# A change to a kernel

A Trainium2 kernel in raw Bass. Each change is traced through the code before it is run; then its result is given, and at the end why.

## The inputs

From the reference program:

~~~python
kernel_name = 'mk_adj_resnorm_d4_adj_256_e5f05c'
~~~

The reference program's inputs, by name, type and shape:

~~~text
x: float32 [128, 64, 256]
adj: float32 [64, 64]
L0_gnn_W1: float32 [256, 128]
L0_gnn_b1: float32 [128]
L0_gnn_W2: float32 [128, 256]
L0_gnn_b2: float32 [256]
L1_gnn_W1: float32 [512, 256]
L1_gnn_b1: float32 [512]
L1_gnn_g1: float32 [512]
L1_gnn_be1: float32 [512]
L1_gnn_W2: float32 [256, 512]
L1_gnn_b2: float32 [256]
L1_gnn_g2: float32 [256]
L1_gnn_be2: float32 [256]
L2_gnn_W_lin: float32 [256, 256]
L2_gnn_W_val: float32 [256, 256]
L2_gnn_a: float32 [4, 64]
L2_gnn_W_out: float32 [256, 256]
L2_gnn_src: int32 [512]
L2_gnn_dst: int32 [512]
L3_gnn_Wg0: float32 [256, 256]
L3_gnn_bg0: float32 [256]
L3_gnn_Wg1: float32 [256, 256]
L3_gnn_bg1: float32 [256]
L3_gnn_Wih: float32 [4, 1024, 256]
L3_gnn_Whh: float32 [4, 1024, 256]
L3_gnn_bih: float32 [4, 1024]
L3_gnn_bhh: float32 [4, 1024]
~~~

## The kernel

This version passes the check below. Parts that the changes do not touch are left out, as marked.

~~~python
from contextlib import ExitStack, contextmanager
import concourse.bass as bass
from concourse import mybir
F32 = mybir.dt.float32
BF16 = mybir.dt.bfloat16
F16 = mybir.dt.float16
I32 = mybir.dt.int32
ALU = mybir.AluOpType
ACT = mybir.ActivationFunctionType
AX = mybir.AxisListType.X
P = 128
# ... lines 12 to 17 stand in the diff
ROOT2 = 2.0 ** 0.5
class Chain:
    def __init__(self, eng, sem, entries):
        self.eng, self.sem, self.entries, self.n, self.turns = eng, sem, entries, 0, 0
    def go(self, ins):
        ins.then_inc(self.sem, 1)
        self.n += 1
    def link(self, ins):
        self.go(ins)
        self.eng.wait_ge(self.sem, self.turns + self.n)
    @contextmanager
    def loop(self, count, per_turn, start=0):
        at, outer = self.n, self.turns
        self.eng.sem_inc(self.entries, 1)
        with self.eng.Fori(start, start + count) as i:
            self.turns = outer + (i - start) * per_turn
            yield i
            assert self.n - at == per_turn, (self.n - at, per_turn)
        self.n, self.turns = at + count * per_turn, outer
TABLES = dict(eye=N, not_eye=N, below=N, first=N, from_first=N, tie=N, sub=N, sup=N, same=LEVELS * N,
              last=LEVELS * N, head=LEVELS * N, headcol=LEVELS)
def table_slices():
    at, out = 0, {}
    for name, w in TABLES.items():
        out[name] = (at, at + w)
        at += w
    return out, at
def constant_tables():
    import numpy as np
    p = np.arange(N)[:, None]
    c = np.arange(N)[None, :]
    parts = dict(eye=p == c, not_eye=p != c, below=p > c + 1, first=p == c + 1, from_first=p > c,
                 tie=(c - p) * TIE, sub=c == p - 1, sup=c == p + 1)
    parts["same"] = np.concatenate([p // (2 << l) == c // (2 << l) for l in range(LEVELS)], 1)
    parts["last"] = np.concatenate([(c % (2 << l) == (1 << l) - 1) + 0 * p for l in range(LEVELS)], 1)
    parts["head"] = np.concatenate([(c % (2 << l) == (1 << l)) + 0 * p for l in range(LEVELS)], 1)
    parts["headcol"] = np.concatenate([p % (2 << l) == (1 << l) for l in range(LEVELS)], 1)
    return np.concatenate([parts[k].astype(np.float32) for k in TABLES], 1)
class Mem:
    def __init__(self, nc, ctx):
        self.nc, self.ctx = nc, ctx
        self.previous_signals, self.previous_sems = ExitStack(), []
        self.ps = ctx.enter_context(nc.psum_tensor("ps", [P, 8 * 512], F32))
    def sb(self, name, shape, dt=F32):
        return self.ctx.enter_context(self.nc.sbuf_tensor(name, shape, dt))
    def sem(self, name):
        return self.ctx.enter_context(self.nc.semaphore(name))
def clear_previous(m, pool):
    for s in m.previous_sems:
        pool.sem_clear(s)
def scope(nc, m, ctx):
    held, signals = [], ExitStack()
    def sb(name, shape, dt=F32):
        return ctx.enter_context(nc.sbuf_tensor(name, shape, dt))
    def sem(name):
        held.append(signals.enter_context(nc.semaphore(name)))
        return held[-1]
    def clear():
        with nc.Block() as block:
            @block.gpsimd
            def _(pool):
                for s in held:
                    pool.sem_clear(s)
    def leave():
        m.previous_signals.close()
        m.previous_signals, m.previous_sems = signals, held
    sem.clear, sem.leave = clear, leave
    return sb, sem
def second_layer(m):
    return ("l1_w1", m.l1_w1, m.scales[:, 1:2]), ("l1_w2", m.l1_w2, m.scales[:, 2:3])
def spectral_basis(nc, m, io):
    with ExitStack() as ctx:
        sb, sem = scope(nc, m, ctx)
        at, width = table_slices()
        tab = sb("tab", [N, width])
        T = {k: tab[:, a:b] for k, (a, b) in at.items()}
        eye = T["eye"]
        adj2 = sb("adj2", [N, 2, N])
        ones = sb("ones", [N, P])
        mat = sb("mat", [N, 3 * N])
# ... lines 98 to 112 left out
        ps = m.ps
# ... lines 114 to 117 left out
        dve_step = sem("eig_dve_step")
# ... lines 119 to 151 left out
        with nc.Block() as block:
            @block.sync
            def _(sp):
# ... lines 155 to 170 left out
            def _(pool):
# ... lines 172 to 180 left out
                first, w = m.first, m.weights
# ... lines 182 to 218 left out
            def _(act):
# ... lines 220 to 238 left out
                first = m.first
                act.activation(absolute[:, 0:P], m.bd_hat[:, :], ACT.Abs)
                act.activation(absolute[:, P:2 * P], m.bd_adj[:, :], ACT.Abs)
                act.activation(squares[:, 0, :], m.first["l3_w0"].rearrange("p k m -> p (k m)"), ACT.Square)
                act.activation(squares[:, 1, :], m.first["l3_w1"].rearrange("p k m -> p (k m)"), ACT.Square)\
                    .then_inc(squares_in, 1)
                values = [first[k].rearrange("p k m -> p (k m)") for k in ("l1_w1", "l1_w2")]
                values += [m.weights["l1_g"][:, 0:4], m.weights["l1_be"][:, 0:4], first["l3_b0"], first["l3_b1"]]
                values += [first[k].rearrange("p k m -> p (k m)") for k in ("l2_wq", "l2_wv", "l2_wo", "l2_heads")]
# ... lines 248 to 251 left out
                for l in range(LEVELS):
# ... lines 253 to 257 left out
                    if l == 4:
                        act.wait_ge(scales_in, 1)
                        for name, halves, scale in second_layer(m):
                            act.activation(halves[:, 0, :, :], m.first[name], ACT.Copy, scale=scale)
# ... lines 262 to 266 left out
                    act.activation(c(59), c(58), ACT.Sqrt).then_inc(sq2_out, 1)
                    act.wait_ge(sq2_in, l * 2 + 2)
                    act.activation(c(59), c(58), ACT.Sqrt).then_inc(sq2_out, 1)
            @block.tensor
            def _(pe):
                pe.wait_ge(tables_in, 16)
                pe.wait_ge(turn_in, 1)
                pe.matmul(ps[:, 0:N], dup[:, 0:P], eye, start=True, stop=True)
                pe.matmul(ps[:, 512:512 + N], dup[:, P:2 * P], eye, start=True, stop=True).then_inc(turn_out, 1)
                def q_update(k):
                    pe.wait_ge(q_row_in, k + 1)
                    pe.matmul(ps[0:N, 2560:2560 + N], row_scaled[k % 2][:, :], row_q[:, :], start=True, stop=True)\
                        .then_inc(q_update_out, 1)
                def q_product(k):
                    pe.wait_ge(q_in, k + 1)
                    pe.matmul(ps[0:1, 1536:1536 + N], vecs[:, k:k + 1], mat[:, N:2 * N], start=True, stop=True)\
                        .then_inc(q_v_out, 1)
                def update(k):
                    scaled = row_scaled[k % 2]
                    pe.matmul(ps[0:N, 2048:2048 + N], scaled[:, :], row_u[:, :], start=True, stop=False)
                    pe.matmul(ps[0:N, 2048:2048 + N], row_u[:, :], scaled[:, :], start=False, stop=True)\
                        .then_inc(update_out, 1)
                def next_column(k):
                    scaled, column = row_scaled[k % 2], slice(k + 1, k + 2)
                    pe.matmul(ps[0:N, 3584:3585], scaled[:, :], row_u[:, column], start=True, stop=False)
                    pe.matmul(ps[0:N, 3584:3585], row_u[:, :], scaled[:, column], start=False, stop=True)\
                        .then_inc(column_out, 1)
                for k in range(reflectors):
                    pe.wait_ge(tail_in, k + 1)
                    pe.matmul(ps[0:N, 3072:3074], tails[:, k, 0:1].broadcast_to([N, N]), tails[:, k, :],
                              start=True, stop=True).then_inc(pair_out, 1)
                    pe.matmul(ps[0:1, 512:512 + N], tails[:, k, 0:1], eye, start=True, stop=True).then_inc(x_row_out, 1)
                    if k:
                        update(k - 1)
                    pe.wait_ge(a_in, k + 1)
                    pe.wait_ge(v_in, k + 1)
                    pe.matmul(ps[0:1, 1024:1024 + N], vecs[:, k:k + 1], mat[:, turned(k)], start=True, stop=True)\
                        .then_inc(a_v_out, 1)
                    if k:
                        q_product(k - 1)
                    pe.wait_ge(scaled_in, k + 1)
                    pe.wait_ge(rows_in, k + 1)
                    next_column(k)
                    if k:
                        q_update(k - 1)
                update(reflectors - 1)
                q_product(reflectors - 1)
                q_update(reflectors - 1)
                pe.wait_ge(turn_in, 2)
                pe.matmul(ps[0:N, 0:N], ones[:, 0:N], signs[:, :], start=True, stop=True)
                for l in range(LEVELS):
                    mm = pe.matmul(ps[0:N, 512 + l:513 + l], T["same"][:, l * N:(l + 1) * N], heads[:, l:l + 1],
                                   start=True, stop=True)
                mm.then_inc(turn_out, 1)
                def over_rows(l):
                    bank = ps[:, 3584:4096]
                    if l == 0:
                        pe.wait_ge(bd_zero, 5)
                        pe.wait_ge(squares_in, 11)
                        for j in range(2):
                            for k in range(2):
                                mm = pe.matmul(bank[:, j * D:(j + 1) * D], all_ones[:, :], squares[:, j, k * D:(k + 1) * D],
                                               start=k == 0, stop=k == 1)
                    else:
                        pe.wait_ge(found_in, 1)
                        pe.matmul(bank[:, 0:2 * P], all_ones[:, :], absolute[:, :], start=True, stop=True)
                        mm = pe.matmul(bank[:, 2 * P:2 * P + 10], all_ones[:, :], sums[:, :], start=True, stop=True)
                    mm.then_inc(over_rows_out, 1)
                def project(g):
                    if g == 0:
                        pe.wait_ge(found_in, 2)
                    if g:
                        pe.wait_ge(xw_in, g)
                    q = g * G // 16
                    if g * G % 16 == 0:
                        pe.wait_ge(xt_in[q % 2], 16 * (q // 2 + 1))
                    for t in range(G):
                        row = (g * G % 16 + t) * P
                        for k in range(2):
                            mm = pe.matmul(ps[:, 3584 + t * P:3584 + (t + 1) * P], xt[q % 2][:, k, row:row + P],
# ... lines 347 to 360 stand in the diff
                    pe.wait_ge(z_in, l + 1)
                    pe.matmul(ps[0:N, 1536:1536 + N], ones[:, 0:N], spread[:, 4 * N:5 * N], start=True, stop=True)\
                        .then_inc(z_out, 1)
                    if l < 2:
# ... lines 365 to 375 stand in the diff
                pe.wait_ge(turn_in, 3)
                pe.matmul(ps[0:N, 0:N], vt[:, :], eye, start=True, stop=True).then_inc(turn_out, 1)
                pe.wait_ge(turn_in, 4)
                pe.matmul(ps[:, 512:512 + N], dup[:, 0:P], big[0][:, :], start=True, stop=True)
                pe.matmul(ps[:, 1024:1024 + N], dup[:, P:2 * P], mat[:, N:2 * N], start=True, stop=True)\
                    .then_inc(turn_out, 1)
            @block.vector
            def _(dve):
                ch = Chain(dve, dve_step, dve_turns)
                link, go = ch.link, ch.go
                tt, ts, stt = dve.tensor_tensor, dve.tensor_scalar, dve.scalar_tensor_tensor
                A = mat[:, 0:N]
                dve.wait_ge(tables_in, 16)
                dve.wait_ge(adj_in, 32)
                link(dve.memset(ones[:, :], 1.0))
                link(dve.memset(col[:, :], 0.0))
                link(dve.tensor_reduce(c(0), adj2[:, :, :], mybir.AxisListType.XY, ALU.add))
                link(tt(big[0][:, :], adj2[:, 0, :], eye, ALU.mult))
                link(dve.tensor_reduce(c(1), big[0][:, :], AX, ALU.add))
                link(tt(c(2), c(0), c(1), ALU.subtract))
                link(ts(c(3), c(2), 1.0, None, ALU.add))
                link(dve.tensor_copy(c(0), c(2)))
                link(ts(c(1), c(2), 0.0, None, ALU.is_gt))
                ts(c(2), c(2), 1e-30, None, ALU.max).then_inc(sqrt_in, 1)
                dve.wait_ge(sqrt_out, 1)
                link(dve.reciprocal(c(4, 2), c(4, 2)))
                link(tt(c(4), c(4), c(1), ALU.mult))
                link(tt(big[1][:, :], adj2[:, 0, :], adj2[:, 1, :], ALU.add))
                link(ts(big[2][:, :], eye, c(0), None, ALU.mult))
                link(stt(big[1][:, :], big[1][:, :], -0.5, big[2][:, :], ALU.mult, ALU.add))
                link(tt(big[3][:, :], adj2[:, 0, :], eye, ALU.add))
                for h in range(2):
                    link(ts(dup[:, h * N:(h + 1) * N], big[1][:, :], c(4), None, ALU.mult))
                link(ts(dup[:, P:P + N], big[3][:, :], c(5), None, ALU.mult))
                dve.tensor_copy(dup[:, P + N:2 * P], dup[:, P:P + N]).then_inc(turn_in, 1)
                dve.wait_ge(turn_out, 1)
                link(ts(A, ps[0:N, 0:N], c(4), None, ALU.mult))
                link(dve.tensor_copy(mat[:, N:2 * N], eye))
                dve.wait_ge(bd_zero, 4)
                link(ts(m.bd_hat[0:N, 0:N], ps[0:N, 512:512 + N], c(5), None, ALU.mult))
                link(dve.tensor_copy(m.root_deg2[0:N, :], c(5)))
                link(dve.tensor_copy(m.root_deg2[N:P, :], c(5)))
                link(ts(m.bd_hat[N:P, N:P], ps[N:P, 512:512 + N], m.root_deg2[N:P, :], None, ALU.mult))
                square, alpha = ps[0:N, 3072:3073], ps[0:N, 3073:3074]
                half_sign, some, least, signed, size, gamma, inverse, minus = (c(i) for i in range(17, 25))
                go(ts(twice[:, :], T["first"][:, 0:reflectors], 2.0, None, ALU.mult))
                link(dve.tensor_copy(tails[:, :, 1], T["first"][:, 0:reflectors]))
                def reflect(k):
                    e_k, mask = T["first"][:, k:k + 1], T["from_first"][:, k:k + 1]
                    update = ps[0:N, 2048:2048 + N]
                    if k == 0:
                        tt(tails[:, k, 0:1], A[:, k:k + 1], mask, ALU.mult).then_inc(tail_in, 1)
                        dve.sem_inc(a_in, 1)
                        dve.sem_inc(q_in, 1)
                    else:
                        dve.wait_ge(column_out, k)
                        before = mat[:, turned(k - 1)]
                        stt(tails[:, k, 0:1], ps[0:N, 3584:3585], before[:, k:k + 1], mask, ALU.add, ALU.mult)\
                            .then_inc(tail_in, 1)
                    if k > 1:
                        q_done(k - 2)
                    dve.wait_ge(tail_in, k + 1)
                    dve.wait_ge(sqrt_out, k + 2)
                    go(ts(half_sign, alpha, 0.0, -0.5, ALU.is_ge, ALU.add))
                    sign_at = ch.n
                    go(stt(signed, alpha, 0.0, twice[:, k:k + 1], ALU.is_ge, ALU.mult))
                    go(stt(opposite[:, :], e_k, c(7), tails[:, k, 0:1], ALU.mult, ALU.subtract))
                    opposite_at = ch.n
                    dve.wait_ge(dve_step, sign_at)
                    go(ts(size, alpha, half_sign, 2.0, ALU.mult, ALU.mult))
                    go(ts(least, square, 1e-30, None, ALU.max))
                    least_at = ch.n
                    dve.wait_ge(dve_step, opposite_at)
                    stt(vecs[:, k:k + 1], signed, c(7), opposite[:, :], ALU.mult, ALU.subtract).then_inc(v_in, 1)
                    go(ts(some, square, 1e-28, None, ALU.is_gt))
                    dve.wait_ge(dve_step, least_at)
                    go(stt(gamma, size, c(7), least, ALU.mult, ALU.add))
                    gamma_at = ch.n
                    if k:
                        dve.wait_ge(update_out, k)
# ... lines 456 to 522 left out
                def merge(l):
# ... lines 524 to 602 left out
                    for _ in range(NEWTON):
# ... lines 604 to 689 left out
class LayerNorm:
    def __init__(self, nc, m, sb, sem, tag):
        self.nc, self.m = nc, m
        self.var, self.root, self.corr = (sb(f"{tag}_{k}", [P, TILES]) for k in ("var", "root", "corr"))
        self.var_in, self.root_out, self.scales_in = (sem(f"{tag}_{k}") for k in ("var_in", "root_out", "scales_in"))
# ... lines 695 to 709 left out
def load_weights(m, io, sp):
    for k, v in (*m.first.items(), *m.weights.items()):
# ... lines 712 to 786 left out
        before = len([k for k in range(1, n) if k % self.SLOTS == n % self.SLOTS])
# ... lines 788 to 799 left out
def two_products(nc, m, io):
    ps, heads = m.ps, 2
# ... lines 802 to 804 left out
    with ExitStack() as ctx:
# ... lines 806 to 809 left out
        both = [sb(f"l3_both{s}", [P, 2 * GR]) for s in range(2)]
# ... lines 811 to 826 left out
        with nc.Block() as block:
            @block.gpsimd
            def _(pool):
# ... lines 830 to 837 left out
            def _(sp):
# ... lines 839 to 843 left out
            def _(pe):
# ... lines 845 to 895 left out
            def _(act):
# ... lines 897 to 927 left out
            def _(dve):
# ... lines 929 to 971 left out
def spectral_filter(nc, m):
    ps, w = m.ps, m.first
# ... lines 974 to 976 left out
    with ExitStack() as ctx:
# ... lines 978 to 983 left out
        with nc.Block() as block:
            @block.gpsimd
            def _(pool):
                clear_previous(m, pool)
            @block.tensor
            def _(pe):
# ... lines 990 to 1021 left out
            def _(act):
# ... lines 1023 to 1028 left out
            def _(dve):
                for name, halves, scale in second_layer(m):
                    dve.scalar_tensor_tensor(halves[:, 1, :, :], m.first[name], scale, halves[:, 0, :, :],
# ... lines 1032 to 1064 left out
def batch_normed(nc, m):
    ps, w = m.ps, m.weights
# ... lines 1067 to 1071 left out
    with ExitStack() as ctx:
# ... lines 1073 to 1101 left out
        with nc.Block() as block:
            @block.gpsimd
            def _(pool):
# ... lines 1105 to 1110 left out
            def _(pe):
# ... lines 1112 to 1162 left out
            def _(act):
# ... lines 1164 to 1210 left out
            def _(dve):
# ... lines 1212 to 1291 left out
BT = TILES // BLOCKS
# ... lines 1293 to 1296 left out
def graph_attention(nc, m, io):
    ps, eye, X = m.ps, m.weights["eye"], m.X
    def bank(k, n=1):
# ... lines 1300 to 1302 left out
    with ExitStack() as ctx:
# ... lines 1304 to 1370 left out
        with nc.Block() as block:
            @block.sync
            def _(sp):
# ... lines 1374 to 1388 left out
            def _(pool):
# ... lines 1390 to 1398 left out
            def _(pe):
# ... lines 1400 to 1459 left out
                def idle_products(n):
                    for _ in range(n):
# ... lines 1462 to 1508 left out
                for q in range(BLOCKS):
                    first, after = q * BT, (q + 1) * BT
                    if q:
                        pe.wait_ge(added, first)
                    for t in range(BT):
                        if t + 1 < BT:
                            queries_values(first + t + 1)
# ... lines 1516 to 1523 left out
                        if t:
                            scores(first + t - 1)
                        if t + 2 < BT:
                            turn(first + t + 2)
                        gathers(first + t)
# ... lines 1529 to 1573 left out
                    sums(first)
                    for t in range(1, BT):
                        sums(first + t)
                        output(first + t - 1)
# ... lines 1578 to 1582 left out
            def _(act):
# ... lines 1584 to 1624 left out
                for q in range(BLOCKS):
                    first, after = q * BT, (q + 1) * BT
                    for t in range(BT):
                        if t + 1 < BT:
                            keep_values(first + t + 1)
                        if t + 2 < BT:
                            keep_turned_x(first + t + 2)
                        clip_sums(first + t)
                        if t + 3 < BT:
                            norm(first + t + 3)
# ... lines 1635 to 1653 left out
                    for t in range(BT):
                        keep_sums_turned(first + t)
# ... lines 1656 to 1663 left out
            def _(dve):
# ... lines 1665 to 1765 left out
                for q in range(BLOCKS):
                    first, after = q * BT, (q + 1) * BT
                    for t in range(BT):
                        if t + 1 < BT:
                            split_queries(first + t + 1)
                        if t + 2 < BT:
                            keep_turned_rest(first + t + 2)
# ... lines 1773 to 1777 left out
                        clip_sums(first + t)
# ... lines 1779 to 1819 left out
                    keep_sums_rest(first)
                    for t in range(BT + 2):
                        u = first + t
# ... lines 1823 to 1846 left out
def skip_lstms(nc, m, io):
    ps, T = m.ps, m.T
    with ExitStack() as ctx:
# ... lines 1850 to 1890 left out
        with nc.Block() as block:
            @block.sync
            def _(sp):
# ... lines 1894 to 1907 left out
            def _(pe):
# ... lines 1909 to 1950 left out
            def _(act):
# ... lines 1952 to 1972 left out
            def _(dve):
# ... lines 1974 to 2008 left out
            def _(pool):
# ... lines 2010 to 2029 left out
def add_and_store(nc, m, out):
    SLOTS = 4
    ps, halves = m.ps, halves_by_nodes(m.T)
    with ExitStack() as ctx:
# ... lines 2034 to 2045 left out
        with nc.Block() as block:
            @block.gpsimd
            def _(pool):
                clear_previous(m, pool)
            @block.sync
            def _(sp):
# ... lines 2052 to 2058 left out
            def _(pe):
# ... lines 2060 to 2076 left out
            def _(dve):
# ... lines 2078 to 2103 left out
            def _(act):
# ... lines 2105 to 2122 left out
def program(nc, io, out):
    with ExitStack() as ctx:
# ... lines 2125 to 2135 left out
        with ExitStack() as second:
            m.l1_w1, m.l1_w2 = (second.enter_context(nc.sbuf_tensor(f"{k}_halves", [P, 2] + shape, F16))
                                for k, shape in (("l1_w1", [2, 512]), ("l1_w2", [4, D])))
            with ExitStack() as inner:
# ... lines 2140 to 2142 left out
                m.first = {k: sb(k, [P] + shape)[(slice(None),) * (1 + len(shape))] for k, shape in FIRST_WEIGHTS.items()}
# ... lines 2144 to 2155 left out
FIRST_WEIGHTS = dict(l0_w1=[2, P], l0_w2=[1, D], l0_b1=[1], l0_b2=[D], l1_w1=[2, 512], l1_w2=[4, D],
                     l2_wq=[2, D + HEADS], l2_wv=[2, D], l2_wo=[2, D], l2_heads=[2, HEADS], **LAST_WEIGHTS)
WEIGHTS = dict(eye=[P], l1_b=[6], l1_g=[6], l1_be=[6])
def kernel(**inputs):
# ... lines 2160 to 2175 left out
    given = dict(
        adj=a["adj"], adj_t=a["adj"].T, tables=constant_tables(), x=a["x"].reshape(ROWS, D),
        x_t=chunks(a["x"].reshape(ROWS, D).T),
        l0_w1=chunks(a["L0_gnn_W1"]), l0_w2=chunks(a["L0_gnn_W2"]), l0_b1=column(a["L0_gnn_b1"]),
# ... lines 2180 to 2211 left out
~~~

## The check

Each version is built for the chip and then run in the instruction-level simulator with its race detector on. The run must end, and the outputs must be finite and agree with the reference within bounds. A version can fail by a data race, a semaphore race, a deadlock, NaN or inf, wrong values, a read of memory that it has not written, or a refusal by the build. The simulator fills memory that was never written with NaN and refuses most reads of bytes that still belong to an earlier tile.

## Change 1, to the kernel above

~~~diff
--- before.py
+++ after.py
@@ -12,6 +12,7 @@
 N = 64
 D = 256
 LEVELS = 6
+LONG_WAITS = 180, 185, 96, 92, 120, 150
 NEWTON = 14
 TIE = 2.0 ** -30
 BIG = 1e30
@@ -347,14 +348,22 @@
                                            m.first["l0_w1"][:, k, :], start=k == 0, stop=k == 1)
                     mm.then_inc(xw_out, 1)
                 pe.wait_ge(m.weights_in, m.weights_total)
+                def unread_products(n):
+                    w = m.first["l0_w1"][:, 0, :]
+                    for _ in range(n):
+                        pe.matmul(ps[:, 1024:1024 + P], w, w, start=True, stop=True)
                 def spread_d(l):
                     pe.wait_ge(d_in, l + 1)
                     pe.matmul(ps[0:N, 2048:2048 + N], ones[:, 0:N], spread[:, 0:N], start=True, stop=True).then_inc(d_out, 1)
                 spread_d(0)
                 for l in range(LEVELS):
+                    if l:
+                        unread_products(12)
                     pe.wait_ge(mass_in, l + 1)
                     pe.matmul(ps[0:N, 2560:2560 + N], ones[:, 0:N], spread[:, N:2 * N], start=True, stop=True)\
                         .then_inc(mass_out, 1)
+                    if l:
+                        unread_products(6)
                     pe.wait_ge(marks_in, l + 1)
                     pe.matmul(ps[0:N, 3072:3072 + 2 * N], ones[:, 0:N], spread[:, 2 * N:4 * N], start=True, stop=True)\
                         .then_inc(marks_out, 1)
@@ -365,11 +374,13 @@
                         over_rows(l)
                     for g in projected[l]:
                         project(g)
+                    unread_products(LONG_WAITS[l])
                     pe.wait_ge(factors_in, l + 1)
                     pe.matmul(ps[0:N, 0:N], big[8][:, :], eye, start=True, stop=True)
                     pe.matmul(ps[0:N, 512:512 + N], big[9][:, :], eye, start=True, stop=True).then_inc(factors_out, 1)
                     if l + 1 < LEVELS:
                         spread_d(l + 1)
+                    unread_products(6)
                     pe.wait_ge(new_in, l + 1)
                     pe.matmul(ps[0:N, 1024:1024 + N], big[10][:, :], vt[:, :], start=True, stop=True)\
                         .then_inc(basis_out, 1)
~~~

### Trace

1. Hunks in order.
- Hunk 1 adds `LONG_WAITS = 180, 185, 96, 92, 120, 150`, six integers indexed by `l`.
- Hunk 2 adds `unread_products(n)` on the tensor queue: n matmuls of `m.first["l0_w1"][:, 0, :]` with itself into `ps[:, 1024:1024 + P]`, with no semaphore. It calls it with 12 at the head of each turn with `l` > 0, and with 6 before the `marks_in` wait.
- Hunk 3 calls it with `LONG_WAITS[l]` before the `factors_in` wait, and with 6 before the `new_in` wait.

2. Index and shape. `LEVELS` is 6 and the tuple has six entries, so `l` = 0..5 stays in range. `FIRST_WEIGHTS` gives `l0_w1=[2, P]`, so the slice is 128 partitions by 128 columns. As stationary and moving operand it yields a 128 by 128 fp32 output, 512 bytes per partition. Both operands are in SBUF and the output is in PSUM, which is legal for the tensor engine.

3. Is `l0_w1` loaded before the first new read? `pe.wait_ge(m.weights_in, m.weights_total)` stands directly above the definition, and `load_weights` walks `m.first.items()`. Its body is mostly left out, but the same tensor feeds `project` behind this same wait. The products only read it, so they cannot disturb `project`.

4. Which bank is written? A bank holds 512 fp32, so column 1024 begins bank 2, and the products cover columns 1024..1151 on all four quadrants. The loop's other tensor outputs go to bank 4 (2048, d), bank 5 (2560, mass), bank 6 (3072, marks), bank 3 (1536, z), bank 7 (3584, projections and row sums) and banks 0 and 1 (factors). One loop output shares bank 2: `pe.matmul(ps[0:N, 1024:1024 + N], big[10][:, :], vt[:, :], start=True, stop=True).then_inc(basis_out, 1)`. The overlap is exact: partitions 0..63, columns 1024..1087.

5. First trip, `l` = 0. The guarded calls are skipped. 180 products run before `factors_in` and 6 before `new_in`. Bank 2's earlier user is `a_v`, the product with `vecs` for each reflector. Its readers feed the later reflector rows, and the queue passed `turn_in` >= 2 before this loop, after the reflections. The reading lines are left out, so nothing is charged here. The basis product then writes bank 2 last, in queue order after the 6, so its value is intact when `basis_out` becomes 1.

6. Turn `l` = 1. Immediately after that basis matmul the queue meets `if l: unread_products(12)`. Does any wait sit between them? Old lines 365 to 375 are all visible in the diff, and the basis matmul with its increment ends the loop body. The head of the body has no wait before the 12 products; `pe.wait_ge(mass_in, l + 1)` comes after them. So the tensor engine goes straight from signalling `basis_out` = 1 to overwriting the same 64 by 64 words, each with `start=True`, which overwrites.

7. Who consumes the basis product? Its reader is in the left-out `merge`. The product has `basis_out` as its completion signal and multiplies `vt`, and after the loop `vt` is transposed by `pe.matmul(ps[0:N, 0:N], vt[:, :], eye, ...)`, so the accumulated basis must be taken out of bank 2. That reader cannot start before `basis_out`. The 12 products are held by nothing that follows `basis_out`. Hence read and write are unordered, whichever engine reads. The Trainium skill's PSUM page adds that a tensor write and another engine's read on one bank and quadrant at once raise a collision and return wrong data.

8. Could an earlier wait order them anyway? The last wait before the basis product is `new_in` >= `l` + 1, which precedes the product and so cannot cover a read of its result. `mass_in` >= 2 might cover it, but only for products behind that wait. The order is missing for the 12.

9. Middle and last trips. At `l` = 3 the same pattern follows the basis product of `l` = 2. At `l` = 5 the basis product is followed by `pe.wait_ge(turn_in, 3)`, so that one is not overwritten by the new products. Five turns are exposed.

10. Remaining calls. The new matmuls increment nothing, so no semaphore count changes, and they wait on nothing, so no cycle is added. Each has its own start and stop and writes bank 2 alone, so no open accumulation group in another bank is touched.

11. Weighing. Wrong values in the eigenbasis would also follow when the overwrite wins, but the unordered access itself exists on every schedule from the turn `l` = 1 and would be reported first. The forecast is a data race on bank 2 between the 12 unread products and the reader of the basis product.

Verdict before the run: it fails with a data race (chance of passing: 5 in 100).

### Result

The version failed with a data race.

~~~text
PsumBankConflict: PSUM bank conflict (core 0): DVE READ(ps) and the earlier PE WRITE(ps) both use PSUM bank 2, partitions 0-31, and nothing orders them: the earlier instruction is PE instruction #776 and engine DVE is only synchronized with PE instructions through #765.
Prior Instruction I-1967 :  PE Matmult out=[dt.float32@ps_set+1024:[[4096, 128], [1, 128]]] in=[dt.float32@l0_w1_set:[[256, 128], [1, 128]], dt.float32@l0_w1_set:[[256, 128], [1, 128]]] start_tensor_calc=True stop_tensor_calc=True tile_size=(128, 128) tile_position=(0, 0) 
Current Instruction I-5304 : DVE TensorCopy wait:S[dc_basis_out]>=1 out=[dt.float32@vt_set:[[64, 64], [1, 64]]] in=[dt.float32@ps_set+1024:[[4096, 64], [1, 64]]]  update:S[eig_dve_step]++1
~~~

## Trying a fix

Steps 6 and 7 found this fault. PE #776 (I-1967) is one of the 12 products at `l` = 1; DVE's `TensorCopy` into `vt` (I-5304), waiting only for `basis_out` >= 1, covers PE through #765. Those early products need a bank already read.

~~~diff
--- before.py
+++ after.py
@@ -349,8 +349,8 @@
                     mm.then_inc(xw_out, 1)
                 pe.wait_ge(m.weights_in, m.weights_total)
-                def unread_products(n):
+                def unread_products(n, at=1024):
                     w = m.first["l0_w1"][:, 0, :]
                     for _ in range(n):
-                        pe.matmul(ps[:, 1024:1024 + P], w, w, start=True, stop=True)
+                        pe.matmul(ps[:, at:at + P], w, w, start=True, stop=True)
                 def spread_d(l):
                     pe.wait_ge(d_in, l + 1)
@@ -359,10 +359,10 @@
                 for l in range(LEVELS):
                     if l:
-                        unread_products(12)
+                        unread_products(12, 0)
                     pe.wait_ge(mass_in, l + 1)
                     pe.matmul(ps[0:N, 2560:2560 + N], ones[:, 0:N], spread[:, N:2 * N], start=True, stop=True)\
                         .then_inc(mass_out, 1)
                     if l:
-                        unread_products(6)
+                        unread_products(6, 0)
                     pe.wait_ge(marks_in, l + 1)
                     pe.matmul(ps[0:N, 3072:3072 + 2 * N], ones[:, 0:N], spread[:, 2 * N:4 * N], start=True, stop=True)\
~~~

Both early groups move to bank 0, last written by the previous turn's factors. Those likely form `big[10]`, so `new_in` should follow their readers, and bank 0 is next written after `factors_in`. The later groups stay in bank 2 behind `z_in`, which likely needs the copied `vt`. No count or space changes. The risk is a left-out reader of bank 0 after `new_in`, or a basis copy after `z_in`; both seem unlikely. Chance of passing: 82 in 100.

The patched version passed the check.

The run confirms that the reported overlap is gone and that no other fault shows in the simulator; the patched version was not run on a chip. The patch cures the fault, adds no wait and keeps every product. That bank 0's readers finish before `new_in`, and the copy into `vt` before `z_in`, were guesses at left-out lines. The move before `marks_in` was not tested alone, so its need is unproven.

## Why change 1 failed

The rule is the PSUM page's, and the check's message applies it: accesses by two engines to one bank and quadrant must be ordered. Before the change, the next printed tensor write to bank 2 after a basis product stood behind a later `new_in`, or after the last turn behind `turn_in` >= 4.

A chip would be harmed (not run): the PSUM page says such an overlap raises `PSUM_COLLISION` and colliding reads mostly return wrong data. Even without overlap in time, an earlier overwrite loses the basis product.

The trace in hindsight. The forecast before the first run was right. Step 6 decided it, and its finding holds. Step 7 inferred the reader, since `merge` is left out; the message settles it as a DVE copy into `vt`. Step 8 left open whether `mass_in` orders the copy, and step 5 the earlier readers of bank 2. The message settles neither, though the patched version passes with the 180 products of the first turn still on bank 2.

To carry over. When filler matmuls are added to a tensor queue, find every access that another engine makes to the banks and quadrants they write, and check that it is ordered against the fillers, including across the loop's turn. A product that is still to be read must be read before the first filler that overwrites it.
